# A change to a kernel

A Trainium2 kernel in Tile for eight cores. Each change is traced through the code before it is run; then its result is given, and at the end why.

## The inputs

From the reference program:

~~~python
kernel_name = 'mk_flamingo_gated_d1_seqx_r8_e5e71d'
~~~

The reference program's inputs, by name, type and shape, before any split over the cores:

~~~text
x: bfloat16 [32, 128, 128]
ctx_2048: bfloat16 [32, 128, 256]
mask_BxS2_fk1: bfloat16 [32, 128]
g_xattn: bfloat16 [1]
g_ffn: bfloat16 [1]
L0_xattn_W_src: bfloat16 [256, 256]
L0_xattn_b_src: bfloat16 [256]
L0_xattn_W_tgt: bfloat16 [128, 128]
L0_xattn_b_tgt: bfloat16 [128]
L0_xattn_W_out: bfloat16 [128, 256]
L0_xattn_b_out: bfloat16 [128]
L0_ffn_router_w: bfloat16 [8, 128]
L0_ffn_w1: bfloat16 [8, 128, 512]
L0_ffn_w2: bfloat16 [8, 512, 128]
~~~

## The kernel

This version passes the check below.

~~~python
import concourse.bass as bass
from concourse import mybir
BF = mybir.dt.bfloat16
F32 = mybir.dt.float32
I32 = mybir.dt.int32
AF = mybir.ActivationFunctionType
OP = mybir.AluOpType
AX = mybir.AxisListType
ALL = ("core_a", "core_b", "hbm")
NEG = -30000.0
NB = 4
def input_shard_spec():
    return {
        "x": (ALL, None, None),
        "ctx_2048": (ALL, None, None),
        "mask_BxS2_fk1": (ALL, None),
    }
def kernel(tc, ins, outs):
    nc = tc.nc
    out = outs[0][:, :, :]
    ins = {k: (v[:] if len(v.shape) == 1 else v[tuple(slice(None) for _ in v.shape)]) for k, v in ins.items()}
    with (
        tc.manual_schedule(),
        tc.sbuf_pool(name="const", bufs=1) as cp,
        tc.sbuf_pool(name="work", bufs=2) as wp,
        tc.psum_pool(name="ps", bufs=2) as pp,
    ):
        body(tc, nc, out, ins, cp, wp, pp)
def body(tc, nc, out, ins, cp, wp, pp):
    mm = nc.tensor.matmul
    tr = nc.tensor.transpose
    def sm(dt=F32):
        return pp.tile([128, 512 if dt == F32 else 1024], dt, name="sm", bufs=4)
    def big():
        return pp.tile([128, 8, 128], F32, name="big", bufs=2)
    x_sb = [cp.tile([128, 2, 128], BF, name=f"x_sb{g}") for g in range(2)]
    ctx_sb = cp.tile([128, NB, 256], BF, name="ctx_sb")
    ws_sb = cp.tile([128, 2, 256], BF, name="ws_sb")
    wt_sb = cp.tile([128, 128], BF, name="wt_sb")
    wo_sb = cp.tile([128, 256], BF, name="wo_sb")
    rowsA = cp.tile([128, 128], BF, name="rowsA")
    rowsK = cp.tile([128, 128], BF, name="rowsK")
    rowsB = cp.tile([128, 128], BF, name="rowsB")
    dum = cp.tile([128, 512], BF, name="dum")
    ident = cp.tile([128, 128], BF, name="ident")
    hm8 = cp.tile([128, 8], BF, name="hm8")
    hmf = cp.tile([128, 8, 128], BF, name="hmf")
    ones = cp.tile([128, 128], BF, name="ones")
    epsc = cp.tile([128, 1], F32, name="epsc")
    mhalf = cp.tile([128, 2], F32, name="mhalf")
    w1_sb = [cp.tile([128, 2, 512], BF, name=f"w1_{i}") for i in range(4)]
    w2_sb = [cp.tile([128, 2, 4, 128], BF, name=f"w2_{i}") for i in range(4)]
    wsb = cp.tile([128, 512], BF, name="wsb")
    wtT = cp.tile([128, 128], BF, name="wtT")
    cT = cp.tile([128, 2, NB, 128], BF, name="cT")
    colA = cp.tile([128, 8], F32, name="colA")
    colK = cp.tile([128, 2], F32, name="colK")
    tmb = cp.tile([128, NB * 128], BF, name="tmb")
    mbias = cp.tile([128, NB], F32, name="mbias")
    KT = cp.tile([128, NB, 128], BF, name="KT")
    V = cp.tile([128, NB, 8, 17], BF, name="V")
    xnT = [cp.tile([128, 256], BF, name=f"xnT{g}") for g in range(2)]
    QT = [cp.tile([128, 256], BF, name=f"QT{g}") for g in range(2)]
    qe = [cp.tile([128, 8, 128], BF, name=f"qe{b}") for b in range(NB)]
    rwT = cp.tile([128, 8], BF, name="rwT")
    gt = cp.tile([128, 2], F32, name="gt")
    rowsG = cp.tile([128, 128], BF, name="rowsG")
    woG = cp.tile([128, 256], BF, name="woG")
    x2nT = [cp.tile([128, 256], BF, name=f"x2nT{g}") for g in range(2)]
    acc = [cp.tile([128, 2, 128], F32, name=f"acc{g}") for g in range(2)]
    cw = [cp.tile([128, 2, 8], F32, name=f"cw{g}") for g in range(2)]
    bad = cp.tile([128, 32], BF, name="bad")
    mine = [cp.tile([128, 260], BF, name="mine0"), cp.tile([128, 256], BF, name="mine1")]
    every = [cp.tile([128, 8, 260], BF, name="every0"), cp.tile([128, 8, 256], BF, name="every1")]
    unsafe = cp.tile([1, 1], I32, name="unsafe")
    nc.scalar.preload_act_table_set("natural_log_exp_and_others")
    nc.vector.memset(rowsA[:], 0.0)
    nc.vector.memset(rowsK[:], 0.0)
    nc.vector.memset(rowsB[:], 0.0)
    nc.vector.memset(dum[:], 0.0)
    nc.vector.memset(epsc[:], 1e-5)
    nc.vector.memset(mhalf[:], -0.5)
    nc.vector.memset(ones[:], 1.0)
    def load_x(g):
        nc.sync.dma_start(
            out=x_sb[g][:], in_=ins["x"][2 * g:2 * g + 2].rearrange("b (q i) d -> (b q) i d", i=2)
        )
    load_x(0)
    nc.sync.dma_start(out=ctx_sb[:], in_=ins["ctx_2048"].rearrange("b s f -> s b f"))
    nc.sync.dma_start(out=ws_sb[:], in_=ins["L0_xattn_W_src"].rearrange("(k o) f -> o k f", o=128))
    nc.sync.dma_start(out=rowsA[0:4, :], in_=ins["mask_BxS2_fk1"])
    nc.sync.dma_start(out=wt_sb[:], in_=ins["L0_xattn_W_tgt"])
    nc.sync.dma_start(out=rowsA[4:5, :], in_=ins["L0_xattn_b_tgt"].unsqueeze(0))
    nc.sync.dma_start(out=rowsK[0:2, :], in_=ins["L0_xattn_b_src"].rearrange("(k p) -> k p", p=128))
    load_x(1)
    nc.sync.dma_start(out=wo_sb[:], in_=ins["L0_xattn_W_out"])
    nc.sync.dma_start(out=rowsB[9:10, 0:1], in_=ins["g_xattn"].unsqueeze(0))
    nc.sync.dma_start(out=rowsB[9:10, 1:2], in_=ins["g_ffn"].unsqueeze(0))
    nc.sync.dma_start(out=rowsB[0:1, :], in_=ins["L0_xattn_b_out"].unsqueeze(0))
    nc.sync.dma_start(out=rowsB[1:9, :], in_=ins["L0_ffn_router_w"])
    for i in range(4):
        es = slice(2 * i, 2 * i + 2)
        nc.sync.dma_start(out=w1_sb[i][:], in_=ins["L0_ffn_w1"][es].rearrange("e d h -> d e h"))
        nc.sync.dma_start(out=w2_sb[i][:], in_=ins["L0_ffn_w2"][es].rearrange("e (p c) d -> p e c d", c=4))
    nc.gpsimd.memset(ident[:], 0.0)
    nc.gpsimd.affine_select(
        out=ident[:], in_=ident[:], compare_op=OP.not_equal, fill=1.0, base=0,
        pattern=[[-1, 128]], channel_multiplier=1,
    )
    nc.gpsimd.memset(hm8[:], 0.25)
    nc.gpsimd.affine_select(
        out=hm8[:], in_=hm8[:], compare_op=OP.is_ge, fill=0.0, base=0,
        pattern=[[-16, 8]], channel_multiplier=1,
    )
    nc.gpsimd.affine_select(
        out=hm8[:], in_=hm8[:], compare_op=OP.is_ge, fill=0.0, base=15,
        pattern=[[16, 8]], channel_multiplier=-1,
    )
    nc.gpsimd.memset(V[:, :, :, 16], 1.0)
    nc.gpsimd.memset(mine[0][:], 0.0)
    nc.scalar.copy(hmf[:], hm8[:].unsqueeze(2).broadcast_to([128, 8, 128]))
    def filler(n, t=None, w=512):
        t = t or sm()
        for _ in range(n):
            mm(t[:, 0:w], dum[:, 0:128], dum[:, 0:w], start=True, stop=True)
    pd = big()
    filler(5, pd[:].rearrange("p h t -> p (h t)"))
    def stats(src, mv):
        st = wp.tile([128, 6], F32, name="st", bufs=4)
        nc.vector.bn_stats(st[:], src)
        nc.vector.bn_aggr(mv, st[:])
    def rstd_act(mv):
        ln = wp.tile([128, 2], F32, name="ln")
        nc.scalar.activation(ln[:], mv[:, :, 1], AF.Ln, bias=epsc[:])
        rs = wp.tile([128, 2], F32, name="rs")
        nc.scalar.activation(rs[:], ln[:], AF.Exp, scale=-0.5)
        return rs
    def rstd_pool(mv):
        ve = wp.tile([128, 2], F32, name="ve")
        nc.vector.tensor_scalar_add(ve[:], mv[:, :, 1], 1e-5)
        rs = wp.tile([128, 2], F32, name="rs")
        nc.gpsimd.tensor_tensor(rs[:], ve[:], mhalf[:], op=OP.pow)
        return rs
    def ln1(g):
        mv = wp.tile([128, 2, 2], F32, name="mv")
        for i in range(2):
            stats(x_sb[g][:, i, :], mv[:, i, :])
        rs = rstd_act(mv)
        xn = wp.tile([128, 2, 128], BF, name="xn")
        for i in range(2):
            nc.vector.tensor_scalar(
                xn[:, i, :], x_sb[g][:, i, :], mv[:, i, 0:1], rs[:, i:i + 1], op0=OP.subtract, op1=OP.mult
            )
        return xn
    def ln1_T(g, xn):
        px = sm(BF)
        for i in range(2):
            tr(px[:, i * 128:(i + 1) * 128], xn[:, i, :], ident[:])
        nc.vector.tensor_copy(
            xnT[g][:].rearrange("d (p i) -> d i p", i=2), px[:, 0:256].rearrange("d (i p) -> d i p", i=2)
        )
    def q_proj(g):
        pq = sm()
        mm(pq[:, 0:256], wtT[:], xnT[g][:], start=True, stop=True)
        return pq
    def q_evac(g, pq, i):
        r = slice(i * 128, (i + 1) * 128)
        nc.vector.scalar_tensor_tensor(
            QT[g][:, r], pq[:, r], colA[:, 4:5], tmb[:, g * 256 + i * 128:g * 256 + (i + 1) * 128],
            op0=OP.add, op1=OP.mult,
        )
    def q_expand(b, eng):
        g, i = divmod(b, 2)
        eng.tensor_tensor(
            qe[b][:], QT[g][:, i * 128:(i + 1) * 128].unsqueeze(1).broadcast_to([128, 8, 128]), hmf[:], op=OP.mult
        )
    def wsT(j, k):
        o = (j * 2 + k) * 128
        return wsb[:, o:o + 128]
    pc = sm(BF)
    xn0 = ln1(0)
    for j in range(2):
        for b in range(NB):
            o = (j * 4 + b) * 128
            tr(pc[:, o:o + 128], ctx_sb[:, b, j * 128:(j + 1) * 128], ident[:])
    nc.scalar.copy(cT[:, 0].rearrange("p b s -> p (b s)"), pc[:, 0:512])
    pw = sm(BF)
    for j in range(2):
        for k in range(2):
            o = (j * 2 + k) * 128
            tr(pw[:, o:o + 128], ws_sb[:, k, j * 128:(j + 1) * 128], ident[:])
    nc.scalar.copy(wsb[:], pw[:, 0:512])
    ln1_T(0, xn0)
    tr(pw[:, 512:640], wt_sb[:], ident[:])
    nc.vector.tensor_copy(wtT[:], pw[:, 512:640])
    nc.vector.tensor_copy(cT[:, 1].rearrange("p b s -> p (b s)"), pc[:, 512:1024])
    pcol = sm(BF)
    tr(pcol[:, 0:128], rowsA[:], ident[:])
    nc.vector.tensor_copy(colA[:, 0:5], pcol[:, 0:5])
    nc.vector.tensor_scalar(mbias[:], colA[:, 0:4], 0.0, NEG, op0=OP.is_equal, op1=OP.mult)
    pm = sm()
    for b in range(NB):
        mm(pm[:, b * 128:(b + 1) * 128], ident[:, b:b + 1].broadcast_to([128, 128]), rowsA[:], start=True, stop=True)
    nc.scalar.copy(tmb[:], pm[:])
    pq = q_proj(0)
    tr(pcol[:, 128:256], rowsK[:], ident[:])
    nc.vector.tensor_copy(colK[:], pcol[:, 128:130])
    q_evac(0, pq, 0)
    q_expand(0, nc.vector)
    q_evac(0, pq, 1)
    kv = big()
    for j in range(2):
        mm(kv[:, 0:4, :], wsT(j, 0), cT[:, j].rearrange("p b s -> p (b s)"), start=(j == 0), stop=(j == 1))
    nc.scalar.activation(KT[:], kv[:, 0:4, :], AF.Identity, bias=colK[:, 0:1])
    for b in range(NB):
        for j in range(2):
            mm(kv[:, 4 + b, :], cT[:, j, b, :], wsT(j, 1), start=(j == 0), stop=(j == 1))
    nc.scalar.copy(V[:, :, :, 0:16], kv[:, 4:8, :].rearrange("p b (h d) -> p b h d", h=8))
    def scores(b, nmT=None, selr=None):
        ST = big()
        for g in range(2):
            gs = slice(g * 4, g * 4 + 4)
            mm(ST[:, gs, :], KT[:, b, :], qe[b][:, gs, :], start=True, stop=nmT is None)
            if nmT is not None:
                for h in range(g * 4, g * 4 + 4):
                    mm(ST[:, h, :], selr[:, h, :], nmT[:], start=False, stop=(h % 4 == 3))
        return ST
    def probs(b, ST):
        P = wp.tile([128, 8, 128], BF, name="P", bufs=3)
        nc.scalar.activation(P[:], ST[:], AF.Exp, bias=mbias[:, b:b + 1])
        return P
    def weighted(b, P, pu):
        o = (b % 2) * 136
        for h in range(8):
            mm(pu[:, o + h * 17:o + h * 17 + 17], P[:, h, :], V[:, b, h, :], start=True, stop=True)
    def normalise(b, pu):
        o = (b % 2) * 136
        u3 = pu[:, o:o + 136].rearrange("p (h d) -> p h d", d=17)
        rd = wp.tile([128, 8], F32, name="rd")
        nc.vector.reciprocal(rd[:], u3[:, :, 16])
        un = wp.tile([128, 8, 16], BF, name="un")
        nc.vector.tensor_tensor(
            un[:], u3[:, :, 0:16], rd[:].unsqueeze(2).broadcast_to([128, 8, 16]), op=OP.mult
        )
        return un
    def guard(g, pu):
        u3 = pu[:, 0:272].rearrange("p (h d) -> p h d", d=17)
        cl = wp.tile([128, 16], F32, name="cl")
        nc.vector.tensor_scalar(cl[:], u3[:, :, 16], 1e30, 1e-30, op0=OP.min, op1=OP.max)
        nc.vector.tensor_tensor(bad[:, g * 16:g * 16 + 16], cl[:], u3[:, :, 16], op=OP.not_equal)
    def u_T(b, un, pt, uT):
        i = b % 2
        tr(pt[:, i * 128:(i + 1) * 128], un[:].rearrange("p h d -> p (h d)"), ident[:])
        nc.vector.tensor_scalar_add(uT[:, i * 128:(i + 1) * 128], pt[:, i * 128:(i + 1) * 128], colK[:, 1:2])
    def resid(g):
        pa = sm()
        mm(pa[:, 0:256], ident[:], x_sb[g][:].rearrange("p i d -> p (i d)"), start=True, stop=False)
        mm(
            pa[:, 0:256], ident[:, 0:1].broadcast_to([128, 128]),
            rowsG[:].unsqueeze(1).broadcast_to([128, 2, 128]), start=False, stop=False,
        )
        for i in range(2):
            mm(pa[:, i * 128:i * 128 + 128], xnT[g][:, i::2], woG[:, 0:128], start=False, stop=False)
        return pa
    def project(g, pa, uT):
        for i in range(2):
            r = slice(i * 128, i * 128 + 128)
            mm(pa[:, r], uT[:, i::2], woG[:, 128:256], start=False, stop=(i == 1))
    def ln2(g, pa, rstd):
        mv = wp.tile([128, 2, 2], F32, name="mv2")
        for i in range(2):
            stats(pa[:, i * 128:i * 128 + 128], mv[:, i, :])
        rs = rstd(mv)
        nc.scalar.copy(acc[g][:].rearrange("p i d -> p (i d)"), pa[:, 0:256])
        x2n = wp.tile([128, 2, 128], BF, name="x2n")
        for i in range(2):
            nc.vector.tensor_scalar(
                x2n[:, i, :], pa[:, i * 128:i * 128 + 128], mv[:, i, 0:1], rs[:, i:i + 1],
                op0=OP.subtract, op1=OP.mult,
            )
        return x2n
    def x2_T(g, x2n):
        pt2 = sm(BF)
        for i in range(2):
            tr(pt2[:, i * 128:(i + 1) * 128], x2n[:, i, :], ident[:])
        nc.vector.tensor_copy(x2nT[g][:], pt2[:, 0:256])
    def logits(g):
        pl = sm()
        for i in range(2):
            mm(pl[:, i * 8:i * 8 + 8], x2nT[g][:, i * 128:i * 128 + 128], rwT[:], start=True, stop=True)
        return pl
    def router(g, pl):
        lg = wp.tile([128, 2, 8], F32, name="lg")
        nc.vector.tensor_copy(lg[:].rearrange("p b e -> p (b e)"), pl[:, 0:16])
        m8 = wp.tile([128, 2, 8], F32, name="m8")
        dl = wp.tile([128, 2, 8], F32, name="dl")
        mr = wp.tile([128, 2, 8], F32, name="mr")
        for i in range(2):
            nc.vector.max(m8[:, i, :], lg[:, i, :])
        nc.vector.tensor_tensor(dl[:], lg[:], m8[:, :, 0:1].broadcast_to([128, 2, 8]), op=OP.subtract)
        th = wp.tile([128, 2, 8], F32, name="th")
        nc.scalar.activation(th[:], dl[:], AF.Tanh, scale=0.5)
        nc.vector.memset(m8[:, :, 2:8], 3.0e38)
        for i in range(2):
            nc.vector.match_replace(mr[:, i, :], m8[:, i, :], lg[:, i, :], -3.0e38)
        sel = wp.tile([128, 2, 8], F32, name="sel")
        nc.vector.tensor_tensor(sel[:], mr[:], lg[:], op=OP.not_equal)
        den = wp.tile([128, 2, 8], F32, name="den")
        nc.vector.tensor_scalar(den[:], th[:], -1.0, 1.0, op0=OP.mult, op1=OP.add)
        nc.vector.reciprocal(den[:], den[:])
        ex = wp.tile([128, 2, 8], F32, name="ex")
        nc.vector.scalar_tensor_tensor(ex[:], th[:], 1.0, den[:], op0=OP.add, op1=OP.mult)
        es = wp.tile([128, 2, 8], F32, name="es")
        nc.vector.tensor_tensor(es[:], ex[:], sel[:], op=OP.mult)
        s1 = wp.tile([128, 2, 2], F32, name="s1")
        nc.vector.tensor_reduce(s1[:, 0, :], ex[:], axis=AX.X, op=OP.add)
        nc.vector.tensor_reduce(s1[:, 1, :], es[:], axis=AX.X, op=OP.add)
        s2 = wp.tile([128, 2], F32, name="s2")
        nc.vector.scalar_tensor_tensor(s2[:], s1[:, 0, :], 1e-9, s1[:, 1, :], op0=OP.mult, op1=OP.add)
        nc.vector.reciprocal(s2[:], s2[:])
        nc.vector.scalar_tensor_tensor(
            cw[g][:], es[:], gt[:, 1:2], s2[:].unsqueeze(2).broadcast_to([128, 2, 8]), op0=OP.mult, op1=OP.mult
        )
    def mm1(g, e):
        hp = big()
        hp4 = hp[:].rearrange("p (c i) t -> p c (i t)", c=4)
        for c in range(4):
            mm(hp4[:, c, :], w1_sb[e // 2][:, e % 2, c::4], x2nT[g][:], start=True, stop=True)
        hs = wp.tile([128, 4, 256], BF, name="hs", bufs=3)
        nc.scalar.activation(hs[:], hp4, AF.Gelu)
        return hs
    def mm2(g, e, hs):
        yp = sm()
        for i in range(2):
            for c in range(4):
                mm(
                    yp[:, i * 128:i * 128 + 128], hs[:, c, i * 128:i * 128 + 128], w2_sb[e // 2][:, e % 2, c, :],
                    start=(c == 0), stop=(c == 3),
                )
        return yp
    def combine(g, e, yp):
        for i in range(2):
            dst = mine[g][:, i * 128:i * 128 + 128] if e == 7 else acc[g][:, i, :]
            nc.vector.scalar_tensor_tensor(
                dst, yp[:, i * 128:i * 128 + 128], cw[g][:, i, e:e + 1], acc[g][:, i, :], op0=OP.mult, op1=OP.add
            )
    out_v = out.rearrange("(r g b) (q i) d -> g (b q) r (i d)", g=2, b=2, i=2)
    def send(g, dst):
        with tc.collective(replica_groups=[list(range(8))], shared_outs=[dst[:]], sems=1) as cc:
            (recv,) = cc.sems
            inc = cc.remote_dma_broadcast_einops(dst[:], mine[g][:], remote_sem=recv, repeat="R p f -> S p R f")
            cc.wait_inc(recv, inc, acquire=[dst[:]])
    def store(g, src):
        nc.sync.dma_start(out=out_v[g], in_=src[:, :, 0:256])
    xn1 = ln1(1)
    ST0 = scores(0)
    q_expand(1, nc.vector)
    P0 = probs(0, ST0)
    ln1_T(1, xn1)
    ST1 = scores(1)
    pq1 = q_proj(1)
    P1 = probs(1, ST1)
    q_evac(1, pq1, 0)
    q_evac(1, pq1, 1)
    q_expand(2, nc.vector)
    q_expand(3, nc.gpsimd)
    pg = sm()
    mm(pg[:, 0:2], ident[:, 9:10].broadcast_to([128, 128]), rowsB[:, 0:2], start=True, stop=True)
    puA = sm()
    weighted(0, P0, puA)
    nc.scalar.activation(gt[:], pg[:, 0:2], AF.Exp, scale=2.0)
    nc.vector.tensor_scalar_add(gt[:], gt[:], 1.0)
    nc.vector.reciprocal(gt[:], gt[:])
    nc.vector.tensor_scalar(gt[:], gt[:], -2.0, 1.0, op0=OP.mult, op1=OP.add)
    nc.vector.tensor_scalar_mul(rowsG[:], rowsB[:], gt[:, 0:1])
    un0 = normalise(0, puA)
    ptA = sm(BF)
    for j in range(2):
        tr(ptA[:, 256 + j * 128:384 + j * 128], wo_sb[:, j * 128:(j + 1) * 128], ident[:])
    tr(ptA[:, 512:640], rowsB[:], ident[:])
    nc.vector.tensor_scalar_mul(woG[:], ptA[:, 256:512], gt[:, 0:1])
    nc.vector.tensor_copy(rwT[:], ptA[:, 513:521])
    uTA = wp.tile([128, 256], BF, name="uT")
    u_T(0, un0, ptA, uTA)
    ST2 = scores(2)
    P2 = probs(2, ST2)
    weighted(1, P1, puA)
    paA = resid(0)
    un1 = normalise(1, puA)
    u_T(1, un1, ptA, uTA)
    project(0, paA, uTA)
    ST3 = scores(3)
    P3 = probs(3, ST3)
    puB = sm()
    weighted(2, P2, puB)
    x2nA = ln2(0, paA, rstd_act)
    guard(0, puA)
    un2 = normalise(2, puB)
    ptB = sm(BF)
    uTB = wp.tile([128, 256], BF, name="uT")
    u_T(2, un2, ptB, uTB)
    weighted(3, P3, puB)
    paB = resid(1)
    x2_T(0, x2nA)
    plA = logits(0)
    hsA = [mm1(0, 0), mm1(0, 1)]
    un3 = normalise(3, puB)
    u_T(3, un3, ptB, uTB)
    project(1, paB, uTB)
    ypA = [mm2(0, 0, hsA[0])]
    guard(1, puB)
    x2nB = ln2(1, paB, rstd_pool)
    nc.vector.tensor_reduce(mine[0][:, 258:259], bad[:], axis=AX.X, op=OP.max)
    router(0, plA)
    hsA.append(mm1(0, 2))
    x2_T(1, x2nB)
    combine(0, 0, ypA[0])
    plB = None
    prev = (0, 1)
    steps = [(g, e) for g in range(2) for e in range(8)]
    hs = {(0, 1): hsA[1], (0, 2): hsA[2]}
    for n in range(1, 16):
        g, e = steps[n]
        yp = mm2(g, e, hs.pop((g, e)))
        if n + 2 < 16:
            hs[steps[n + 2]] = mm1(*steps[n + 2])
        combine(g, e, yp)
        if n == 2:
            plB = logits(1)
            router(1, plB)
        if n == 7:
            send(0, every[0])
            store(0, every[0])
        if n == 10:
            fl = wp.tile([128, 8], BF, name="fl")
            nc.vector.tensor_copy(fl[:], every[0][:, :, 258])
            pf = sm()
            mm(pf[:, 0:8], ones[:], fl[:], start=True, stop=True)
            nbad = cp.tile([1, 1], F32, name="nbad")
            nc.vector.tensor_reduce(nbad[:], pf[0:1, 0:8], axis=AX.X, op=OP.add)
            nc.vector.tensor_copy(unsafe[:], nbad[:])
    send(1, every[1])
    store(1, every[1])
~~~

## The check

Each version is built for the chip and then run in the instruction-level simulator with its race detector on. The run must end, and the outputs must be finite and agree with the reference within bounds. A version can fail by a data race, a semaphore race, a deadlock, NaN or inf, wrong values, a read of memory that it has not written, or a refusal by the build. The simulator fills memory that was never written with NaN and refuses most reads of bytes that still belong to an earlier tile. Tile gives a tile its slot at its first write; tiles of one tag take their slots in the order in which the code first writes them, while other ready work may be reordered; a deadlock over slots is found when the kernel is built.

## Change 1, to the kernel above

~~~diff
--- before.py
+++ after.py
@@ -33,7 +33,8 @@
         return pp.tile([128, 512 if dt == F32 else 1024], dt, name="sm", bufs=4)
     def big():
         return pp.tile([128, 8, 128], F32, name="big", bufs=2)
-    x_sb = [cp.tile([128, 2, 128], BF, name=f"x_sb{g}") for g in range(2)]
+    x_all = cp.tile([128, 2, 2, 128], BF, name="x_all")
+    x_sb = [x_all[:, g] for g in range(2)]
     ctx_sb = cp.tile([128, NB, 256], BF, name="ctx_sb")
     ws_sb = cp.tile([128, 2, 256], BF, name="ws_sb")
     wt_sb = cp.tile([128, 128], BF, name="wt_sb")
@@ -81,18 +82,16 @@
     nc.vector.memset(epsc[:], 1e-5)
     nc.vector.memset(mhalf[:], -0.5)
     nc.vector.memset(ones[:], 1.0)
-    def load_x(g):
-        nc.sync.dma_start(
-            out=x_sb[g][:], in_=ins["x"][2 * g:2 * g + 2].rearrange("b (q i) d -> (b q) i d", i=2)
-        )
-    load_x(0)
+    nc.sync.dma_start(
+        out=x_all[:].rearrange("p g i d -> p g (i d)"),
+        in_=ins["x"].rearrange("(g b) (q i) d -> (b q) g (i d)", g=2, i=2),
+    )
     nc.sync.dma_start(out=ctx_sb[:], in_=ins["ctx_2048"].rearrange("b s f -> s b f"))
     nc.sync.dma_start(out=ws_sb[:], in_=ins["L0_xattn_W_src"].rearrange("(k o) f -> o k f", o=128))
     nc.sync.dma_start(out=rowsA[0:4, :], in_=ins["mask_BxS2_fk1"])
     nc.sync.dma_start(out=wt_sb[:], in_=ins["L0_xattn_W_tgt"])
     nc.sync.dma_start(out=rowsA[4:5, :], in_=ins["L0_xattn_b_tgt"].unsqueeze(0))
     nc.sync.dma_start(out=rowsK[0:2, :], in_=ins["L0_xattn_b_src"].rearrange("(k p) -> k p", p=128))
-    load_x(1)
     nc.sync.dma_start(out=wo_sb[:], in_=ins["L0_xattn_W_out"])
     nc.sync.dma_start(out=rowsB[9:10, 0:1], in_=ins["g_xattn"].unsqueeze(0))
     nc.sync.dma_start(out=rowsB[9:10, 1:2], in_=ins["g_ffn"].unsqueeze(0))
@@ -142,20 +141,18 @@
         nc.gpsimd.tensor_tensor(rs[:], ve[:], mhalf[:], op=OP.pow)
         return rs
     def ln1(g):
-        mv = wp.tile([128, 2, 2], F32, name="mv")
-        for i in range(2):
-            stats(x_sb[g][:, i, :], mv[:, i, :])
-        rs = rstd_act(mv)
         xn = wp.tile([128, 2, 128], BF, name="xn")
         for i in range(2):
             nc.vector.tensor_scalar(
-                xn[:, i, :], x_sb[g][:, i, :], mv[:, i, 0:1], rs[:, i:i + 1], op0=OP.subtract, op1=OP.mult
+                xn[:, i, :], x_sb[g][:, i, :], mvs[g][:, i, 0:1], rss[g][:, i:i + 1], op0=OP.subtract, op1=OP.mult
             )
         return xn
     def ln1_T(g, xn):
         px = sm(BF)
         for i in range(2):
             tr(px[:, i * 128:(i + 1) * 128], xn[:, i, :], ident[:])
+        return px
+    def ln1_copy(g, px):
         nc.vector.tensor_copy(
             xnT[g][:].rearrange("d (p i) -> d i p", i=2), px[:, 0:256].rearrange("d (i p) -> d i p", i=2)
         )
@@ -177,45 +174,55 @@
     def wsT(j, k):
         o = (j * 2 + k) * 128
         return wsb[:, o:o + 128]
-    pc = sm(BF)
-    xn0 = ln1(0)
+    mvs = [wp.tile([128, 2, 2], F32, name=f"mv_{g}") for g in range(2)]
+    for g in range(2):
+        for i in range(2):
+            stats(x_sb[g][:, i, :], mvs[g][:, i, :])
+    rss = [rstd_act(mvs[g]) for g in range(2)]
+    pc = pp.tile([128, 2, 1024], BF, name="big", bufs=2)
     for j in range(2):
         for b in range(NB):
-            o = (j * 4 + b) * 128
-            tr(pc[:, o:o + 128], ctx_sb[:, b, j * 128:(j + 1) * 128], ident[:])
-    nc.scalar.copy(cT[:, 0].rearrange("p b s -> p (b s)"), pc[:, 0:512])
+            tr(pc[:, j, b * 128:(b + 1) * 128], ctx_sb[:, b, j * 128:(j + 1) * 128], ident[:])
+        nc.scalar.copy(cT[:, j].rearrange("p b s -> p (b s)"), pc[:, j, 0:512])
+    xn0 = ln1(0)
     pw = sm(BF)
     for j in range(2):
         for k in range(2):
             o = (j * 2 + k) * 128
             tr(pw[:, o:o + 128], ws_sb[:, k, j * 128:(j + 1) * 128], ident[:])
-    nc.scalar.copy(wsb[:], pw[:, 0:512])
-    ln1_T(0, xn0)
-    tr(pw[:, 512:640], wt_sb[:], ident[:])
-    nc.vector.tensor_copy(wtT[:], pw[:, 512:640])
-    nc.vector.tensor_copy(cT[:, 1].rearrange("p b s -> p (b s)"), pc[:, 512:1024])
+    px0 = ln1_T(0, xn0)
+    nc.vector.tensor_copy(wsb[:], pw[:, 0:512])
     pcol = sm(BF)
+    tr(pcol[:, 256:384], wt_sb[:], ident[:])
     tr(pcol[:, 0:128], rowsA[:], ident[:])
-    nc.vector.tensor_copy(colA[:, 0:5], pcol[:, 0:5])
-    nc.vector.tensor_scalar(mbias[:], colA[:, 0:4], 0.0, NEG, op0=OP.is_equal, op1=OP.mult)
+    ln1_copy(0, px0)
+    nc.vector.tensor_copy(wtT[:], pcol[:, 256:384])
     pm = sm()
     for b in range(NB):
         mm(pm[:, b * 128:(b + 1) * 128], ident[:, b:b + 1].broadcast_to([128, 128]), rowsA[:], start=True, stop=True)
     nc.scalar.copy(tmb[:], pm[:])
-    pq = q_proj(0)
-    tr(pcol[:, 128:256], rowsK[:], ident[:])
-    nc.vector.tensor_copy(colK[:], pcol[:, 128:130])
-    q_evac(0, pq, 0)
-    q_expand(0, nc.vector)
-    q_evac(0, pq, 1)
+    nc.vector.tensor_copy(colA[:, 0:5], pcol[:, 0:5])
     kv = big()
     for j in range(2):
         mm(kv[:, 0:4, :], wsT(j, 0), cT[:, j].rearrange("p b s -> p (b s)"), start=(j == 0), stop=(j == 1))
-    nc.scalar.activation(KT[:], kv[:, 0:4, :], AF.Identity, bias=colK[:, 0:1])
+    pq = q_proj(0)
+    pk = sm(BF)
+    tr(pk[:, 0:128], rowsK[:], ident[:])
+    nc.vector.tensor_copy(colK[:], pk[:, 0:2])
+    for g in range(2):
+        nc.scalar.activation(
+            KT[:, 2 * g:2 * g + 2, :], kv[:, 2 * g:2 * g + 2, :], AF.Identity, bias=colK[:, 0:1]
+        )
+    q_evac(0, pq, 0)
+    q_expand(0, nc.vector)
     for b in range(NB):
         for j in range(2):
             mm(kv[:, 4 + b, :], cT[:, j, b, :], wsT(j, 1), start=(j == 0), stop=(j == 1))
     nc.scalar.copy(V[:, :, :, 0:16], kv[:, 4:8, :].rearrange("p b (h d) -> p b h d", h=8))
+    q_evac(0, pq, 1)
+    q_expand(1, nc.vector)
+    nc.vector.tensor_scalar(mbias[:], colA[:, 0:4], 0.0, NEG, op0=OP.is_equal, op1=OP.mult)
+    xn1 = ln1(1)
     def scores(b, nmT=None, selr=None):
         ST = big()
         for g in range(2):
@@ -254,7 +261,7 @@
         nc.vector.tensor_scalar_add(uT[:, i * 128:(i + 1) * 128], pt[:, i * 128:(i + 1) * 128], colK[:, 1:2])
     def resid(g):
         pa = sm()
-        mm(pa[:, 0:256], ident[:], x_sb[g][:].rearrange("p i d -> p (i d)"), start=True, stop=False)
+        mm(pa[:, 0:256], ident[:], x_sb[g].rearrange("p i d -> p (i d)"), start=True, stop=False)
         mm(
             pa[:, 0:256], ident[:, 0:1].broadcast_to([128, 128]),
             rowsG[:].unsqueeze(1).broadcast_to([128, 2, 128]), start=False, stop=False,
@@ -266,11 +273,13 @@
         for i in range(2):
             r = slice(i * 128, i * 128 + 128)
             mm(pa[:, r], uT[:, i::2], woG[:, 128:256], start=False, stop=(i == 1))
-    def ln2(g, pa, rstd):
+    def ln2(g, pa, rstd, pu):
         mv = wp.tile([128, 2, 2], F32, name="mv2")
         for i in range(2):
             stats(pa[:, i * 128:i * 128 + 128], mv[:, i, :])
         rs = rstd(mv)
+        if pu is not None:
+            guard(g, pu)
         nc.scalar.copy(acc[g][:].rearrange("p i d -> p (i d)"), pa[:, 0:256])
         x2n = wp.tile([128, 2, 128], BF, name="x2n")
         for i in range(2):
@@ -352,49 +361,47 @@
             cc.wait_inc(recv, inc, acquire=[dst[:]])
     def store(g, src):
         nc.sync.dma_start(out=out_v[g], in_=src[:, :, 0:256])
-    xn1 = ln1(1)
     ST0 = scores(0)
-    q_expand(1, nc.vector)
     P0 = probs(0, ST0)
-    ln1_T(1, xn1)
+    px1 = ln1_T(1, xn1)
+    ln1_copy(1, px1)
     ST1 = scores(1)
     pq1 = q_proj(1)
     P1 = probs(1, ST1)
     q_evac(1, pq1, 0)
+    q_expand(2, nc.vector)
     q_evac(1, pq1, 1)
-    q_expand(2, nc.vector)
-    q_expand(3, nc.gpsimd)
+    q_expand(3, nc.vector)
     pg = sm()
     mm(pg[:, 0:2], ident[:, 9:10].broadcast_to([128, 128]), rowsB[:, 0:2], start=True, stop=True)
-    puA = sm()
-    weighted(0, P0, puA)
     nc.scalar.activation(gt[:], pg[:, 0:2], AF.Exp, scale=2.0)
-    nc.vector.tensor_scalar_add(gt[:], gt[:], 1.0)
-    nc.vector.reciprocal(gt[:], gt[:])
-    nc.vector.tensor_scalar(gt[:], gt[:], -2.0, 1.0, op0=OP.mult, op1=OP.add)
-    nc.vector.tensor_scalar_mul(rowsG[:], rowsB[:], gt[:, 0:1])
-    un0 = normalise(0, puA)
     ptA = sm(BF)
     for j in range(2):
         tr(ptA[:, 256 + j * 128:384 + j * 128], wo_sb[:, j * 128:(j + 1) * 128], ident[:])
     tr(ptA[:, 512:640], rowsB[:], ident[:])
+    puA = sm()
+    weighted(0, P0, puA)
+    ST2 = scores(2)
+    P2 = probs(2, ST2)
+    un0 = normalise(0, puA)
+    nc.vector.tensor_scalar_add(gt[:], gt[:], 1.0)
+    nc.vector.reciprocal(gt[:], gt[:])
+    nc.vector.tensor_scalar(gt[:], gt[:], -2.0, 1.0, op0=OP.mult, op1=OP.add)
     nc.vector.tensor_scalar_mul(woG[:], ptA[:, 256:512], gt[:, 0:1])
+    nc.gpsimd.tensor_scalar_mul(rowsG[:], rowsB[:], gt[:, 0:1])
     nc.vector.tensor_copy(rwT[:], ptA[:, 513:521])
     uTA = wp.tile([128, 256], BF, name="uT")
+    weighted(1, P1, puA)
+    ST3 = scores(3)
+    P3 = probs(3, ST3)
     u_T(0, un0, ptA, uTA)
-    ST2 = scores(2)
-    P2 = probs(2, ST2)
-    weighted(1, P1, puA)
     paA = resid(0)
     un1 = normalise(1, puA)
     u_T(1, un1, ptA, uTA)
     project(0, paA, uTA)
-    ST3 = scores(3)
-    P3 = probs(3, ST3)
     puB = sm()
     weighted(2, P2, puB)
-    x2nA = ln2(0, paA, rstd_act)
-    guard(0, puA)
+    x2nA = ln2(0, paA, rstd_act, puA)
     un2 = normalise(2, puB)
     ptB = sm(BF)
     uTB = wp.tile([128, 256], BF, name="uT")
@@ -408,8 +415,7 @@
     u_T(3, un3, ptB, uTB)
     project(1, paB, uTB)
     ypA = [mm2(0, 0, hsA[0])]
-    guard(1, puB)
-    x2nB = ln2(1, paB, rstd_pool)
+    x2nB = ln2(1, paB, rstd_pool, puB)
     nc.vector.tensor_reduce(mine[0][:, 258:259], bad[:], axis=AX.X, op=OP.max)
     router(0, plA)
     hsA.append(mm1(0, 2))
~~~

### Trace

1. The hunks, in order.
   - `x_sb` becomes two views of one tile `x_all` [128,2,2,128].
   - The two `load_x` DMAs become one DMA.
   - `ln1` loses its statistics and reads `mvs`/`rss`. `ln1_T` returns `px`, and `ln1_copy` does the copy.
   - `pc` moves from tag `sm` to tag `big` as [128,2,1024] BF. The `wsb` copy moves to VectorE. The `wt_sb` transpose goes into `pcol`, and the `rowsK` transpose into a new `sm` tile `pk`. The `KT` activation is split in two. `mbias`, `xn1` and `q_expand(1)` move.
   - `resid` uses `x_sb[g].rearrange`. `ln2` takes `pu` and calls `guard`.
   - `q_expand(3)` moves to VectorE and the `rowsG` multiply to GpSimd. `ptA`, `puA`, scores 2 and 3 and the gate arithmetic are reordered.

2. The load. `"(g b) (q i) d -> (b q) g (i d)"` with g=2, i=2 leaves b=2, q=64. The stride of q is 256 elements and that of b is 16384 = 64·256, so (b q) is a single step of 256 over 128 partitions. Element [b·64+q, g, i·128+d] is x[2g+b, 2q+i, d], the value the two old loads placed there. The destination view has partitions in dim 0 only, then g, then 256 contiguous elements. Shapes are [128,2,256] on both sides.

3. Are all users of `x_sb` valid on views? They are `x_sb[g][:, i, :]` in the statistics and in `ln1`, and `x_sb[g].rearrange("p i d -> p (i d)")` in `resid`. No `x_sb[g][:]` that needs a tile remains, and `load_x` has no caller left. The view is taken before the first write, as `hp4 = hp[:].rearrange(...)` also is. All four (g,i) blocks come from the DMA.

4. `mvs` and `rss` are closure names bound before `ln1(0)` is called. Tag `rs` has two slots: `rss[0]` and `rss[1]` are both live. The third `rs` is written in `ln2(0)`, after `xn0` and `xn1` have read theirs, so its wait is met. The fourth, from `rstd_pool`, takes what `xn1` released. Tag `ln` has two, each read by the next Exp. Tag `st` has four slots for four back-to-back uses. `xn` holds two tiles, `xn0` and `xn1`.

5. `pc` in PSUM: 2·1024·2 = 4096 bytes, equal to `big`'s 8·128·4 = 4096, so `big` stays 2·2 banks and `sm` 4 banks, 8 in all. Row j starts at byte 2048·j, so j=0 fills the first half of one bank and j=1 the first half of the next. The ScalarE copy of j=0 touches another bank than the transposes of j=1. `pc[:, j, 0:512]` is covered by b=0..3 in steps of 128, so nothing unwritten is read.

6. Slots of `big` by first write: `pd`, `pc`, `kv`, `ST0`, `ST1`, `ST2`, `ST3`, then the `hp` tiles. `kv` takes `pd`'s slot, which nothing reads. `ST0` needs `pc`, released by the `cT` copies. `ST1` needs `kv`, released by the ScalarE `V` copy, which is written before `P0`. `ST2` needs `P0` and `ST3` needs `P1`, both earlier on ScalarE. No cycle arises.

7. Slots of `sm`: `pw`, `px0`, `pcol`, `pm` fill four. `pq` needs one release, and the `wsb` copy gives it. `pk` needs a second: `ln1_copy(0, px0)`. On TensorE, `q_proj(0)` already waits on `xnT[0]` and `wtT`, which VectorE makes before it needs `pq`. Next `px1` uses `pcol`'s slot after the `colA` copy, and `pq1` that of `pm` after `tmb`. `pg` and `ptA` use those of `pq` and `pk`; `puA` uses `px1`'s.

8. Later `sm` life: `ptA`, `puA`, `paA` are live, and `puB` takes a fourth. `ptB` follows `u_T(1)`; `paB` follows `ln2(0, paA, rstd_act, puA)`, which ends both `puA` and `paA`. Then `puB`, `ptB`, `paB` and `pt2` are four, and `plA` reuses `pt2` after the `x2nT` copy. `mm2(0,0)` reuses `ptB` after `u_T(3)`, leaving `puB`, `paB`, `plA`, `yp`: four. The next, `x2_T(1)`, comes after `guard(1)` and `x2nB`. The count never exceeds four.

9. Is a value read before it is made in the new order? `wtT` reads `pcol[:, 256:384]` after its transpose. `colA` precedes `q_evac(0, pq, 0)`, as does `tmb`. `colK` from `pk[:, 0:2]` holds the rows formerly at 128:130, and precedes `KT`. `mbias` precedes `P0`. `q_expand(1)` follows `q_evac(0, pq, 1)`, and `q_expand(3)` follows `q_evac(1, pq1, 1)`. The two `KT` slices 0:2 and 2:4 cover all four batches.

10. Bits in `kv`: K accumulates in its first bank. V's groups in the second close one b at a time, so a later `start` clears the bits of finished sums only. `paA` and `paB` keep their single start.

11. The gate: Exp on ScalarE precedes the three VectorE updates of `gt`, and `woG` and `rowsG` read the finished value. The new `nc.gpsimd.tensor_scalar_mul(rowsG[:], rowsB[:], gt[:, 0:1])` touches only SBUF, so the Trainium skill's PSUM rule for GpSimd is not met by it; the scalar is fp32 [128,1]. `resid(0)` reads `rowsG` later on TensorE, a cross-engine dependency that Tile turns into a semaphore.

12. Could `ptA` or `puA` collide within a bank? The Trainium skill's PSUM page makes a TensorE write beside a VectorE read of one bank an error. `woG`'s read of `ptA` stands before `u_T(0)`'s transpose, and `normalise(0)` before `weighted(1)`; Tile serialises same-bank pairs within a tensor. Does that form a ring? VectorE's `un0` waits only for `weighted(0)`, and `weighted(1)` then waits on `un0`. `P3` needs `P0`'s slot, freed by `weighted(0)`, which precedes scores 2. The chain runs forward.

13. `guard` inside `ln2` still reads `puA`/`puB` after both `weighted` calls, into `bad` halves 0:16 and 16:32, before the `tensor_reduce` on `bad`. The collective and the store are untouched.

14. Weighing: no step leaves a fault open. The riskiest new accesses are the GpSimd multiply into `rowsG`, closed by operands all in SBUF, and `pc` under tag `big`, closed by the equal 4096 bytes and the `cT` copies that release it before `ST0`. A pass is forecast. The remaining doubt is a builder rule on the GpSimd operand.

Verdict before the run: it passes the check (chance of passing: 90 in 100).

### Result

The version passed the check.

## Why change 1 passed

A near version deadlocked:

~~~text
concourse.bass_interp.DeadlockException: Deadlock detected!
Tile sm_414 (needed by I-415, InstMatmult from kernel.py::292) is waiting for a slot of tag 'sm' (without tag= or offset=, a tile's tag is its name) of pool 'ps' (bufs=4); all of that tag's slots are held by sm_316, sm_369, sm_397, sm_409.
If the tiles on a line above must be live at the same time, raise bufs= for their tag or give some of them another tag.
Core 0, ins I-416, InstMatmult from kernel.py::292 deadlocked waiting for instruction I-415, InstMatmult from kernel.py::292 to start in instruction I-416
[cut]
~~~

From that version to this one:

~~~diff
--- before.py
+++ after.py
@@ -274,9 +274,11 @@
             r = slice(i * 128, i * 128 + 128)
             mm(pa[:, r], uT[:, i::2], woG[:, 128:256], start=False, stop=(i == 1))
-    def ln2(g, pa, rstd):
+    def ln2(g, pa, rstd, pu):
         mv = wp.tile([128, 2, 2], F32, name="mv2")
         for i in range(2):
             stats(pa[:, i * 128:i * 128 + 128], mv[:, i, :])
         rs = rstd(mv)
+        if pu is not None:
+            guard(g, pu)
         nc.scalar.copy(acc[g][:].rearrange("p i d -> p (i d)"), pa[:, 0:256])
         x2n = wp.tile([128, 2, 128], BF, name="x2n")
@@ -400,5 +402,5 @@
     puB = sm()
     weighted(2, P2, puB)
-    x2nA = ln2(0, paA, rstd_act)
+    x2nA = ln2(0, paA, rstd_act, puA)
     un2 = normalise(2, puB)
     ptB = sm(BF)
@@ -408,5 +410,4 @@
     paB = resid(1)
     x2_T(0, x2nA)
-    guard(0, puA)
     plA = logits(0)
     hsA = [mm1(0, 0), mm1(0, 1)]
@@ -415,6 +416,5 @@
     project(1, paB, uTB)
     ypA = [mm2(0, 0, hsA[0])]
-    guard(1, puB)
-    x2nB = ln2(1, paB, rstd_pool)
+    x2nB = ln2(1, paB, rstd_pool, puB)
     nc.vector.tensor_reduce(mine[0][:, 258:259], bad[:], axis=AX.X, op=OP.max)
     router(0, plA)
~~~

The tightest place is tag `sm`, with four one-bank slots. In the passing version `ln2(0, paA, rstd_act, puA)` calls `guard(g, pu)`, the last reader of `puA`. So when `x2_T(0, x2nA)` first writes `pt2`, only `puB`, `ptB` and `paB` are live and `pt2` is the fourth.

In the near version `guard(0, puA)` stood after `x2_T(0, x2nA)`. Then `puA`, `puB`, `ptB` and `paB` held all four slots when the transpose needed `pt2`. The message shows this: `sm_414`, needed by I-415, waits while `sm_316`, `sm_369`, `sm_397` and `sm_409` hold everything. Counting from the hunk header puts `kernel.py::292` on the `tr` in `x2_T`; the four ids are likely `puA`, `puB`, `ptB` and `paB`, which the message does not name. The release of `puA` waited on a read written later: under `tc.manual_schedule()` VectorE issues `guard(0, puA)` only after `x2_T`'s `tensor_copy`, which waits for `pt2`, so I-415 could not start and I-416 stayed behind it.

The rule comes from the message and the code: a tile keeps its slot until its last use, read or write, so under `tc.manual_schedule()` that use must not be written, on its engine, behind work that waits for the tile that needs the slot. The starting kernel kept it with `guard(0, puA)` right after `x2nA`. Moving `guard(1, ...)` into `ln2` was not needed for this: in the near version it already preceded `x2nB`.

The trace in hindsight. Step 8 decided it: it ends both `puA` and `paA` at `ln2(0, paA, rstd_act, puA)` and counts `puB`, `ptB`, `paB` and `pt2` as four, which is exactly where the near version ran out. Step 14 ranks the GpSimd multiply and `pc` as riskiest, though the near run points to the `sm` count. The pass settles for the builder and simulator the doubt about the GpSimd operand; a chip was not run.

To carry over. When a change under `tc.manual_schedule()` moves the last use of a pool tile, or adds first writes of its tag before that use, recount the live tiles of that tag at each such write, and check that the last use is not written, on its engine, behind work that waits for the tile that needs its slot.
